# A change to a kernel

A Trainium2 kernel in raw Bass. Each change is traced through the code before it is run; then its result is given, and at the end why.

## The inputs

From the reference program:

~~~python
kernel_name = 'mk_gps_d1_gnn_r8_c3a2b9'
~~~

The reference program's inputs, by name, type and shape:

~~~text
x: float32 [384, 1024]
src: int32 [6144]
dst: int32 [6144]
edge_type_5: int32 [6144]
L0_gnn_edge_type_weights: float32 [4]
L0_gnn_wq: float32 [1024, 1024]
L0_gnn_bq: float32 [1024]
L0_gnn_wk: float32 [1024, 1024]
L0_gnn_bk: float32 [1024]
L0_gnn_wv: float32 [1024, 1024]
L0_gnn_bv: float32 [1024]
L0_gnn_wiq: float32 [1024, 1024]
L0_gnn_biq: float32 [1024]
L0_gnn_wik: float32 [1024, 1024]
L0_gnn_bik: float32 [1024]
L0_gnn_wiv: float32 [1024, 1024]
L0_gnn_biv: float32 [1024]
L0_gnn_wo: float32 [1024, 1024]
L0_gnn_bo: float32 [1024]
L0_mix_Wq: float32 [1024, 1024]
L0_mix_Wk: float32 [1024, 1024]
L0_mix_Wv: float32 [1024, 1024]
L0_mix_Wo: float32 [1024, 1024]
L0_mix_Wf: float32 [256, 64]
L0_ffn_Wr: float32 [1024, 8]
L0_ffn_br: float32 [8]
L0_ffn_W1: float32 [8, 1024, 2048]
L0_ffn_b1: float32 [8, 2048]
L0_ffn_W2: float32 [8, 2048, 1024]
L0_ffn_b2: float32 [8, 1024]
~~~

## The kernel

This version passes the check below. Parts that the changes do not touch are left out, as marked.

~~~python
from contextlib import ExitStack
import concourse.bass as bass
from concourse import mybir
F32 = mybir.dt.float32
F32R = mybir.dt.float32r
BF16 = mybir.dt.bfloat16
I32 = mybir.dt.int32
U32 = mybir.dt.uint32
ALU = mybir.AluOpType
ACT = mybir.ActivationFunctionType
AX = mybir.AxisListType
P = 128
N = 384
NT = N // P
DM = 1024
KT = DM // P
H = 16
HD = DM // H
FD = 256
E = 6144
EB = 3
ET = E // P // EB
NE = 8
DF = 2048
FT = DF // P
SLOTS = P
ROUNDS = -(-N // SLOTS)
MORE = 1 + (ROUNDS - 1) * NE
EPS = 1e-5
NEG = -1e30
SCALE = HD ** -0.5
PIECE = KT * P
UNIT = 2 * PIECE
RAW = 4
TURN = 2 * RAW
SPLIT = 4
AHEAD = 3
BANKS = 4
TURNS = 11
C = N
LAYER_PIECES = TURNS * TURN
PAIRS = TURN
T_V, V2, T_Q, Q2, T_K, K2, OUT = (PAIRS + 2 * TURN + i * TURN for i in range(7))
WIDE = {k for first, count in ((0, 4), (V2, 4), (OUT, 8)) for k in range(first, first + 2 * count, 2)}
EDGE_AT = [T_V + 6, T_V + 7, *range(V2, T_Q, 2), *range(T_Q, T_K + 2)]
EDGE_SLOT = {k: s for s, k in enumerate(EDGE_AT)}
UNITS = 16
F_TURNS = UNITS // RAW
F_PIECES = 2 * UNITS
FIRST2 = 4
MIX_AT = FIRST2 + 1
WO = OUT + TURN
UP = 3
EDGE_STEPS = 26
MASK_STEPS = 14
PRE = 4
def build(nc, x, edges, etw, bias, wall, wf, wr, br, wffn, bffn, yrows, out):
    rows = yrows
    y_dram = nc.dram_tensor("y_rows", (NE * C, DM), F32, kind="Internal").ap()
    b_dram = nc.dram_tensor("b_dram", (3, NE * 3 * KT, P), BF16, kind="Internal").ap()
    with ExitStack() as ctx:
        def sb(name, shape, dt=F32):
            return ctx.enter_context(nc.sbuf_tensor(name, shape, dt))
        def sem(name):
            return ctx.enter_context(nc.semaphore(name))
        bank = [ctx.enter_context(nc.psum_tensor(f"bank{i}", [P, 512], F32)) for i in range(2 * BANKS)]
# ... lines 67 to 187 left out
        gp_full = sem("gp_full")
        gp_act = sem("gp_act")
        gp_dve = sem("gp_dve")
        hi_copy = sem("hi_copy")
        a_ready = sem("a_ready")
        wf_split = sem("wf_split")
        qk_hi = sem("qk_hi")
# ... lines 195 to 265 left out
        pick2_ready = sem("pick2_ready")
        biased = sem("biased")
        x_in = sem("x_in")
        x_turned = sem("x_turned")
        x_hi = sem("x_hi")
        x_lo = sem("x_lo")
        h_copied = sem("h_copied")
        h_turned = sem("h_turned")
# ... lines 274 to 284 left out
        def gp_bank(name, i):
            return bank[BANKS + gp[name, i] % BANKS]
        def gp_take(eng, name, i):
            n = gp[name, i] - BANKS
            if n >= 0:
                eng.wait_ge(gp_act if gp_by[n] == "act" else gp_dve, gp_by[:n + 1].count(gp_by[n]))
        def gp_wait(eng, name, i):
            eng.wait_ge(gp_full, gp[name, i] + 1)
# ... lines 293 to 300 left out
        def width(k):
            return 2 if k in WIDE else 1
        def ahead(k):
            before = starts[starts.index(k) - 1] if k else 0
            return [n for n in starts if before < n + width(n) - SPLIT <= k]
        def part(k):
            return raw[:, (k // 2) % RAW, (k % 2) * PIECE:(k % 2 + width(k)) * PIECE]
        def ring(m, k):
            return m[:, k % SPLIT:k % SPLIT + width(k), :].rearrange("p a n -> p (a n)")
        def take(eng, n):
# ... lines 311 to 316 left out
            elif n in (2, 3):
                eng.wait_ge(gp_dve, gp_by[:gp["feat", 4 * H - 6 + n] + 1].count("dve"))
            elif n == 6:
                eng.wait_ge(kv_ready, H)
# ... lines 321 to 328 left out
        def ring_bank(n):
            j = n - (K2 - V2 + 2 * NT)
            if j >= 0:
                return proj_bank[j % 2]
            return bank[2 + n] if n < 4 else bank[(2 + n) % 4]
        def feature(h, i):
            b = gp_bank("feat", 4 * h + i)
            if i < 2:
                return qf[h % 2][:, i, :], b[:, 0:N]
            if i == 2:
                return kf[h % 2][:, 0:2, :], b[:, :].rearrange("p (t f) -> p t f", t=2)
            return kf[h % 2][:, 2, :], b[:, 0:FD]
# ... lines 341 to 382 left out
            def unit(g, u, e):
                sp.wait_ge(lo_done, g * F_PIECES + LAYER_PIECES + 2 * u + 2)
                dst = raw[:, u % RAW, :].rearrange("p (j n) -> p j n", j=4)
                if u < 8:
                    for i in range(2):
                        src = wffn[bass.ds(e * UNITS + u // 2 * 2 + i, 1)].rearrange("a p (f h n) -> (a p) f h n", f=2, h=2)
                        sp.dma_start(dst[:, 2 * i:2 * i + 2, :], src[:, :, u % 2, :]).then_inc(raw_in[u % RAW], 16)
                else:
                    src = wffn[bass.ds(e * UNITS + u // 4 * 4, 4)].rearrange("j p (q n) -> p j q n", q=4)
                    sp.dma_start(dst, src[:, :, u % 4, :]).then_inc(raw_in[u % RAW], 32)
            def expert(g, e, e_next, row):
                for u in range(PRE, UNITS):
                    unit(g, u, e)
                    if u == UNITS // 2 and row is not None:
                        sp.wait_ge(x_turned, 2 * g + 2)
                        sp.wait_ge(scattered, 16 * 2 * NT)
                        sp.dma_start(x_slot, rows[bass.ds(row, SLOTS), :]).then_inc(x_in, 16)
                if e_next is not None:
                    for u in range(PRE):
                        unit(g + 1, u, e_next)
# ... lines 403 to 429 left out
        def _(pool):
# ... lines 431 to 465 left out
            def expert(g, e):
                pool.wait_ge(biased, g + 1)
                pool.tensor_copy(pick[:, :], picks[:, bass.ds(e, 1)].to_broadcast([P, P])).then_inc(pick_ready, 1)
            for h in range(H + 4):
# ... lines 470 to 496 left out
            def split2_lo(c):
                for m in range(2):
                    pool.wait_ge(qk_hi, 2 * KT + 2 * c + m + 1)
                    pool.tensor_tensor(qk2[:, m, 1, :], dense[:, m * KT + c, :], qk2[:, m, 0, :].bitcast(F32), ALU.subtract)\
                        .then_inc(qk_lo, 1)
            def mo_low(kh, n):
                pool.wait_ge(mo_hi, n)
                hi_, lo_ = mo_s[kh]
                pool.tensor_tensor(lo_, moT[:, 4 * kh:4 * kh + 4, :], hi_.bitcast(F32), ALU.subtract).then_inc(mo_lo, 1)
            mo_low(1, 1)
            split2_lo(0)
# ... lines 508 to 546 left out
        def _(act):
            seq = [0]
            def link(ins):
                seq[0] += 1
                ins.then_inc(act_seq, 1)
                act.wait_ge(act_seq, seq[0])
            def hi(k):
                if k % 2 == 0:
                    act.wait_ge(raw_in[(k // 2) % RAW], (k // TURN + 1) * 32)
                act.wait_ge(used, k + width(k))
                act.activation(ring(whi, k), part(k), ACT.Copy).then_inc(hi_done, width(k))
            def v_out(o):
                for t in range(NT):
                    if t < NT - 1:
                        act.wait_ge(v_full, (NT - 1) * o + t + 1)
                    else:
                        act.wait_ge(used, 4 * o + 4 + SPLIT)
                    act.activation(v_tok[:, t, H // 2 * o:H // 2 * (o + 1), 0:HD],
                                   bank[NT * o + t][:, :].rearrange("p (h d) -> p h d", d=HD), ACT.Copy).then_inc(v_done, 1)
            def qk_high(c, m):
                if c >= 2:
                    act.wait_ge(gp_full, gp["feat", 8 * (c - 2) + 7] + 1)
                act.wait_ge(used, PAIRS + 2 * c + m + 1 + SPLIT)
                act.activation(qk[c % 2][:, m, 0, :], bank[2 + m][:, 0:N], ACT.Copy).then_inc(qk_hi, 1)
            def t_high(first, n, j, b):
                act.wait_ge(used, first + j + 1 + SPLIT)
                act.activation(T_hi[:, j, :], ring_bank(n)[:, 0:N], ACT.Identity,
                               bias=biases[:, b * KT + j:b * KT + j + 1]).then_inc(t_hi_done, 1)
# ... lines 575 to 608 left out
            def kv_high(g):
                own, other = (slice(HD * (p % 2), HD * (p % 2) + HD) for p in (g, g + 1))
                b = bank[0][:, 0:2 * (HD + 1)].rearrange("p (f d) -> p f d", f=2)
                act.wait_ge(kv_full, g + 1)
                if g >= 2:
                    act.wait_ge(mix_full, g - 1)
                act.activation(kv[g % 2][:, 0, :, own], b[:, :, 0:HD], ACT.Copy)
                act.activation(kv[g % 2][:, 0, :, other], b[:, :, HD:HD + 1].to_broadcast([P, 2, HD]), ACT.Copy).then_inc(kv_hi, 1)
# ... lines 617 to 630 left out
            for h in range(H + 2):
# ... lines 632 to 642 left out
                if h < H:
                    features(h)
            def mo_high(kh):
                act.activation(mo_s[kh][0], moT[:, 4 * kh:4 * kh + 4, :], ACT.Copy).then_inc(mo_hi, 1)
            def split2_hi(c):
                if c >= 1:
                    act.wait_ge(sc_full, NT * 2 * c)
                act.wait_ge(evicted, 4 * KT + c + 1)
                for m in range(2):
                    act.activation(qk2[:, m, 0, :], dense[:, m * KT + c, :], ACT.Copy).then_inc(qk_hi, 1)
# ... lines 653 to 722 left out
                if h < H:
                    act.wait_ge(inv_ready, h + 1)
                    for t in range(1, NT):
                        i = 76 + 16 * (h % 2) + t
                        last = act.activation(prob[h % 2][:, t, :], prob[h % 2][:, t, :], ACT.Copy, scale=small[:, i:i + 1])
                    last.then_inc(prob_act, 1)
            def x2_copy(c):
                act.wait_ge(x2_turned, c + 1)
                act.activation(dense[:, c, :], bank[(0, 1, 3, 7)[c % 4]][:, 0:N], ACT.Copy).then_inc(x2_out, 1)
            def hi_f(g, u):
                act.wait_ge(raw_in[u % RAW], g * F_TURNS * 32 + (TURNS * 32 + (u // RAW + 1) * 32))
                act.wait_ge(used, g * F_PIECES + LAYER_PIECES + SPLIT + 2 * (u - UP))
                act.activation(hi_ring[u % RAW], raw[:, u % RAW, :], ACT.Copy).then_inc(hi_done, 2)
            for k in starts[starts.index(WO) + 1:]:
                for n in ahead(k):
                    hi(n)
            act.wait_ge(used, LAYER_PIECES - 2 + SPLIT)
            hi_f(0, 0)
            for c in range(KT // 2):
                x2_copy(c)
            act.activation(small[:, 156:157], ident[:, 0:1], ACT.Sqrt)
            for c in range(KT // 2, KT):
                x2_copy(c)
            act.wait_ge(var_ready, 2)
            act.activation(small[:, 8:8 + NT], small[:, 4:4 + NT], ACT.Sqrt).then_inc(std_ready, 1)
            act.wait_ge(used, LAYER_PIECES + SPLIT)
            hi_f(0, 1)
            act.wait_ge(nm_ready, 1)
            for t in range(NT):
                act.activation(mo_t[:, t, :], x_tok[:, t, :], ACT.Identity, bias=small[:, 148 + t:149 + t], scale=small[:, t:t + 1]).then_inc(xl_ready, 1)
            hi_f(0, 2)
            def x_high(p):
                for j in range(2):
                    act.wait_ge(x_turned, 2 * p + j + 1)
                    act.activation(xt[:, 4 * j:4 * j + 4, 0, :], bank[6 + j][:, :].rearrange("p (k c) -> p k c", k=4), ACT.Copy).then_inc(x_hi, 1)
            def h_copy(g, b):
                act.wait_ge(used, g * F_PIECES + LAYER_PIECES + SPLIT + 4 * b + 4)
                act.activation(h_row[:, b % 2, :], bank[b % 2][:, :], ACT.Copy).then_inc(h_copied, 1)
            def h_high(g, b):
                act.wait_ge(h_turned, 4 * g + b + 1)
                act.activation(hid[:, 4 * b:4 * b + 4, 0, :], bank[4 + b % 2][:, :].rearrange("p (k c) -> p k c", k=4), ACT.Relu).then_inc(h_hi, 1)
            def y_copy(g, i):
                act.wait_ge(used, g * F_PIECES + LAYER_PIECES + SPLIT + 24 + 8 * i)
                if i == 0:
                    act.wait_ge(y_in, g * 32 + 32)
                act.activation(y_row[:, i * 512:(i + 1) * 512], bank[2 + i][:, :], ACT.Copy).then_inc(y_copied, 1)
            def y_store(g, i, row):
                y_copy(g, i)
                act.wait_ge(y_copied, 2 * g + i + 3)
                act.dma_start(y_dram[bass.ds(row, SLOTS), i * 512:(i + 1) * 512], y_row[:, i * 512:(i + 1) * 512]).then_inc(y_in, 16)
            def expert(g, row):
                for u in range(UNITS):
                    if u in (2, 4, 6, 8):
                        h_copy(g, u // 2 - 1)
                    if u in (3, 5, 7, 9):
                        h_high(g, u // 2 - 1)
                    if row is None and u == 8:
                        act.wait_ge(y_in, g * 32 + 32)
                        act.wait_ge(g_turned, 1)
                        act.activation(backT, bank[6][:, 0:N].rearrange("p (t n) -> p t n", t=NT), ACT.Copy).then_inc(g_out, 1)
                    if u == 12:
                        if row is None:
                            y_copy(g, 0)
                        else:
                            y_store(g, 0, row)
                    if u == 14 and row is not None:
                        x_high(g + 1)
                    if row is not None or u + UP < UNITS:
                        hi_f(g, u + UP)
                if row is None:
                    y_copy(g, 1)
                else:
                    y_store(g, 1, row)
            act.sem_inc(y_copied, 2)
            act.sem_inc(y_in, 32)
            act.wait_ge(zeroed, 16 * (NE * C // P + NE))
            x_high(0)
            act.wait_ge(cent, 1)
            act.activation(rt[:, 1], rt[:, 0], ACT.Exp).then_inc(rexp, 1)
            with act.Fori(0, NE) as g:
                expert(g, g * C)
            act.wait_ge(busy_ready, 4)
            busiest = act.value_load(extra[0:1, 0:1], min_val=0, max_val=NE - 1)
            more = act.value_load(over[0:1, 0:1], min_val=0, max_val=1)
            with act.If(more > 0):
                expert(NE, busiest * C + SLOTS)
                for r in range(1, ROUNDS):
                    with act.Fori(0, NE) as e:
                        expert(r * NE + e + 1, e * C + r * SLOTS)
            expert(more * MORE + NE, None)
        @block.tensor
        def _(pe):
            def piece(k, dst, rhs_hi, rhs_lo, half=None):
                if half != 1:
                    pe.wait_ge(lo_done, k + 1 + TURN)
                w_hi = ring(whi, k).rearrange("p (c o) -> p c o", c=KT)
                w_lo = ring(wlo, k).rearrange("p (c o) -> p c o", c=KT)
                for c in range(KT) if half is None else range(4 * half, 4 * half + 4):
                    pe.matmul(dst, w_hi[:, c, :], rhs_hi[:, c, :], start=(c == 0), stop=False)
                    pe.matmul(dst, w_hi[:, c, :], rhs_lo[:, c, :], start=False, stop=False)
                    last = pe.matmul(dst, w_lo[:, c, :], rhs_hi[:, c, :], start=False, stop=(c == KT - 1))
                if half != 0:
                    last.then_inc(used, 1)
            def wide(k, t, dst, x_hi, x_lo, first, last, chunks=range(4)):
                pe.wait_ge(lo_done, k + 2 + TURN)
                w_hi = ring(whi, k).rearrange("p (j c n) -> p c j n", j=4, c=4)
                w_lo = ring(wlo, k).rearrange("p (j c n) -> p c j n", j=4, c=4)
                out4 = dst[:, :].rearrange("p (j n) -> p j n", j=4)
                tok = slice(t * P, (t + 1) * P)
                for c in chunks:
                    pe.matmul(out4, x_hi[:, c, tok], w_hi[:, c, :, :], start=(first and c == 0), stop=False)
                    pe.matmul(out4, x_hi[:, c, tok], w_lo[:, c, :, :], start=False, stop=False)
                    ins = pe.matmul(out4, x_lo[:, c, tok], w_hi[:, c, :, :], start=False, stop=(last and c == 3))
                return ins
            pe.sem_inc(used, SPLIT)
            pe.wait_ge(consts, 6)
            pe.wait_ge(xn_ready, NT)
            for i in range(KT):
                gp_take(pe, "xnT", i)
                for t in range(NT):
                    last = pe.transpose(gp_bank("xnT", i)[:, t * P:(t + 1) * P], mo_t[:, t, i * P:(i + 1) * P], ident[:, :])
                last.then_inc(gp_full, 1)
            pe.wait_ge(a_ready, KT)
            for k in range(0, PAIRS, 2):
                o, kh = k // 4, k // 2 % 2
                for t in range(NT):
                    if k == 4 and t == 0:
                        pe.wait_ge(b_copied, 6)
                        pe.wait_ge(csum_ready, 1)
                    ins = wide(k, t, bank[NT * o + t], A_hi[:, 4 * kh:4 * kh + 4], A_lo[:, 4 * kh:4 * kh + 4], kh == 0, kh == 1)
                    if t < NT - 1 and kh == 1:
                        ins.then_inc(v_full, 1)
                ins.then_inc(used, 2)
                if k == 0:
                    pe.wait_ge(b_parts, 8)
                    for n in range(3):
                        for i in range(2):
                            w = min(P, NE * 3 * KT - i * P)
                            r = 2 * n + i
                            last = pe.transpose(bank[3 + r // 4][0:w, r % 4 * P:(r % 4 + 1) * P], b_part[n][:, i * P:i * P + w], ident[:, :])
                    last.then_inc(b_turned, 1)
                if k == 2:
                    pe.wait_ge(bo_ready, 1)
                    pe.wait_ge(ones_ready, 1)
                    for j in range(KT):
                        last = pe.matmul(bank[5][:, 0:NE], ones32, wr_sb[:, j, :], start=(j == 0), stop=(j == KT - 1))
                    last.then_inc(csum_full, 1)
                    for j in range(KT):
                        last = pe.matmul(bank[6 + j // 4][:, j % 4 * P:(j % 4 + 1) * P], ones32, bo_diag[:, j, :], start=True, stop=True)
                    last.then_inc(bo_full, 1)
            pe.wait_ge(v_done, NT)
            piece(PAIRS, bank[2][:, 0:N], A_hi, A_lo)
            pe.wait_ge(v_done, 2 * NT)
            piece(PAIRS + 1, bank[3][:, 0:N], A_hi, A_lo)
            pe.wait_ge(wf_split, 2)
            pe.wait_ge(bo_added, 1)
            for h in range(H + 2):
                k = PAIRS + 2 + h
                if h >= 2:
                    g = h - 2
                    pe.wait_ge(kv_ready, g + 1)
                    if g >= 1:
                        pe.wait_ge(mix_done, g)
                    pe.wait_ge(qf_lo, g + 1)
                    for n, (kv_part, q_part) in enumerate(((0, 0), (0, 1), (1, 0))):
                        for f in range(2):
                            last = pe.matmul(bank[1][:, 0:N], kv[g % 2][:, kv_part, f, :], qf_s[g % 2][:, q_part, f, :],
                                             start=(n == 0 and f == 0), stop=(n == 2 and f == 1))
                    last.then_inc(mix_full, 1)
                if k < T_V:
                    pe.wait_ge(qk_lo, h + 1)
                    piece(k, bank[2 + h % 2][:, 0:N], A_hi, A_lo)
                else:
                    take(pe, k - T_V)
                    piece(k, ring_bank(k - T_V)[:, 0:N], A_hi, A_lo)
                if 1 <= h <= H:
                    g = h - 1
                    pe.wait_ge(feat_done, 4 * g + 4)
                    if g >= 1:
                        pe.wait_ge(kv_ready, g)
                    for f in range(2):
                        for t in range(NT):
                            last = pe.matmul(bank[0][:, f * (HD + 1):(f + 1) * (HD + 1)], kf[g % 2][:, t, f * P:(f + 1) * P],
                                             v_tok[:, t, g, :], start=(t == 0), stop=(t == NT - 1))
                    last.then_inc(kv_full, 1)
                if h < H:
                    lo = HD * (h % 2)
                    pe.wait_ge(qk_lo, 2 * (h // 2) + 2)
                    for i in range(4):
                        gp_take(pe, "feat", 4 * h + i)
                        b = gp_bank("feat", 4 * h + i)
                        q, kk = (qk[h // 2 % 2][lo:lo + HD, m] for m in range(2))
                        w = wf_s[lo:lo + HD]
                        for n, (x_part, w_part) in enumerate(((0, 0), (0, 1), (1, 0))):
                            if i < 2:
                                last = pe.matmul(b[:, 0:N], w[:, w_part, i * P:(i + 1) * P], q[:, x_part, :], start=(n == 0), stop=(n == 2))
                        for t in range(0, 2) if i == 2 else range(2, 3) if i == 3 else ():
                            for n, (x_part, w_part) in enumerate(((0, 0), (0, 1), (1, 0))):
                                last = pe.matmul(b[:, (t % 2) * FD:(t % 2 + 1) * FD], kk[:, x_part, t * P:(t + 1) * P],
                                                 w[:, w_part, :], start=(n == 0), stop=(n == 2))
                        last.then_inc(gp_full, 1)
            def edge_slot(s):
                m, j = s // 8, s % 8
                if s == 0:
                    pe.wait_ge(edge_consts, 4)
                    pe.wait_ge(evicted, 4)
                    pe.wait_ge(gp_dve, gp_by[:gp["feat", 4 * H - 1] + 1].count("dve"))
                    for t in range(NT):
                        pe.matmul(bank[BANKS + t][:, 0:N], zero16[:, 0:P], zero16, start=True, stop=True)
                if j < 4:
                    pe.wait_ge(kb_ready, m * 4 + j + 1)
                    if m + j:
                        pe.wait_ge(edup_done, m * EDGE_STEPS + (8 + 4 * j if j else 0))
                    for i in range(4):
                        last = pe.transpose(bank[7][:, i * P:(i + 1) * P], kb[:, i, :], ident[:, :])
                    last.then_inc(ekey_turned, 1)
                else:
                    pe.wait_ge(hots_ready, m * 4 + j - 3)
                    for i in range(4):
                        for t in range(NT):
                            last = pe.matmul(bank[BANKS + t][:, 0:N], hot_s[j % 2][:, i, t * P:(t + 1) * P], hot_d[j % 2][:, i, :],
                                             start=False, stop=True, skip_group_check=True)
                    last.then_inc(hots_used, 1)
            for k in starts:
                if k < PAIRS + 2 + H + 2 or k >= K2 + FIRST2:
                    continue
                if V2 <= k < T_Q:
                    o, kh = (k - V2) // 4, (k - V2) // 2 % 2
                    for t in range(NT):
                        n = KT + NT * o + t
                        if kh == 0:
                            take(pe, n)
                        if k == V2 and t == 0:
                            pe.wait_ge(evicted, KT)
                        ins = wide(k, t, ring_bank(n), T_hi[:, 4 * kh:4 * kh + 4], T_lo[:, 4 * kh:4 * kh + 4], kh == 0, kh == 1)
                        if t < NT - 1 and kh == 1:
                            ins.then_inc(v2_full, 1)
                    ins.then_inc(used, 2)
                else:
                    n = k - T_V if k < V2 else k - V2 + 2 * NT
                    take(pe, n)
                    if k == Q2 or k == K2:
                        pe.wait_ge(evicted, k - V2)
                    if k == K2:
                        pe.wait_ge(mask_read, NT)
                    piece(k, ring_bank(n)[:, 0:N], *((A_hi, A_lo) if k < V2 or T_Q <= k < Q2 or T_K <= k < K2 else (T_hi, T_lo)))
                if k in EDGE_SLOT:
                    edge_slot(EDGE_SLOT[k])
            def mix_tile(i, half):
                j, t = divmod(i, NT)
                o, kh = j % 2, j // 2
                if half == 0:
                    if i >= 2:
# ... lines 976 to 978 left out
                    pe.wait_ge(mo_lo, 2)
                ins = wide(OUT + 2 * j, t, proj_bank[i % 2], *mo_s[kh], True, True, range(2 * half, 2 * half + 2))
                if half == 1:
                    if t < NT - 1:
# ... lines 983 to 985 left out
            def wo_tile(m, t):
                o, kh = m % 2, m // 2
                ins = wide(WO + 2 * m, t, bank[BANKS * o + t], T_hi[:, 4 * kh:4 * kh + 4], T_lo[:, 4 * kh:4 * kh + 4], kh == 0, kh == 1)
                if t == NT - 1:
                    ins.then_inc(used, 2)
                elif kh == 1:
                    ins.then_inc(x2_full, 1)
            def fill(h, half):
# ... lines 994 to 1009 left out
                    lo = HD * (h % 2)
                    q, kk = (qk2[lo:lo + HD, m] for m in range(2))
                    pe.wait_ge(qk_lo, 2 * KT + 2 * (h // 2) + 2)
                    for t in range(NT):
                        if h >= 1:
                            pe.wait_ge(sc_done, NT * (h - 1) + t + 1)
                        for n, (q_part, k_part) in enumerate(((0, 0), (0, 1), (1, 0))):
                            last = pe.matmul(sc_bank[t][:, 0:N], q[:, q_part, t * P:(t + 1) * P], kk[:, k_part, :],
                                             start=(n == 0), stop=(n == 2))
                        last.then_inc(sc_full, 1)
                fill(h, 0)
                if h >= 2:
                    g = h - 2
                    pe.wait_ge(pt_lo, NT * g + NT)
                    pe.wait_ge(v_lo, g + 1)
                    if g >= 1:
                        pe.wait_ge(av_sum, g)
                    for part_ in range(2):
                        for t in range(NT):
                            last = pe.matmul(av_bank[:, 0:N], v_s[:, t, :, :].rearrange("p a d -> p (a d)"), probT[:, part_, t, :],
                                             start=(part_ == 0 and t == 0), stop=(part_ == 1 and t == NT - 1))
                    last.then_inc(av_full, 1)
                if 1 <= h <= H:
                    g = h - 1
                    pe.wait_ge(prob_ready, g + 1)
                    pe.wait_ge(prob_act, g + 1)
                    for mt in range(NT):
                        if mt == NT - 1:
                            fill(h, 1)
                            pe.wait_ge(pt_lo, NT * g + 1)
                        for t in range(NT):
                            last = pe.transpose(pt_bank[mt][:, t * P:(t + 1) * P], prob[g % 2][:, t, mt * P:(mt + 1) * P], ident[:, :])
                        last.then_inc(pt_full, 1)
                else:
                    fill(h, 1)
            def turn_x2(chunks, tiles):
                for c in chunks:
                    b = bank[(0, 1, 3, 7)[c % 4]]
                    if c >= KT // 2 and 0 in tiles:
                        pe.wait_ge(x2_out, c - KT // 2 + 1)
                    for t in tiles:
                        ins = pe.transpose(b[:, t * P:(t + 1) * P], x_tok[:, t, c * P:(c + 1) * P], ident[:, :])
                    if NT - 1 in tiles:
                        ins.then_inc(x2_turned, 1)
            def score(chunks):
                for c in chunks:
                    pe.wait_ge(x2_out, c + 1)
                    for t in range(NT):
                        ins = pe.matmul(bank[2][:, t * NE:(t + 1) * NE], dense[:, c, t * P:(t + 1) * P], wr_sb[:, c, :],
                                        start=False, stop=True, skip_group_check=True)
                return ins
            wo_tile(0, NT - 1)
            for m in range(1, 4):
                if m == 1:
                    pe.wait_ge(pt_lo, NT * H)
                    pe.wait_ge(av_sum, H)
                if m == 2:
                    pe.wait_ge(av_done, KT)
                for t in range(NT):
                    wo_tile(m, t)
                    if m == 3 and t == 0:
                        pe.wait_ge(x2_added, NT)
                        turn_x2(range(KT // 2), range(NT))
                        pe.matmul(bank[2][:, 0:NT * NE], zero16[:, 0:P], zero16[:, 0:NT * NE], start=True, stop=True)
                    if m == 3 and t == 1:
                        score(range(KT // 2))
            for t in range(NT):
                pe.wait_ge(x2_added, NT + t + 1)
                turn_x2(range(KT // 2, KT), (t,))
            score(range(KT // 2, KT)).then_inc(logits, 1)
            pe.wait_ge(sel_ready, 1)
            for t in range(NT + 1):
                r = bank[5][:, t * NE:(t + 1) * NE]
                if t < NT:
                    pe.matmul(r, ones16[:, :], base16[:, :], start=True, stop=False)
                for s in range(min(t + 1, NT)):
                    last = pe.matmul(r, (later16 if s == t else ones16)[:, :], sel16[:, s, :], start=(t == NT and s == 0), stop=(s == min(t, NT - 1)))
            last.then_inc(ranked, 1)
            pe.wait_ge(hot0_ready, 1)
            pe.wait_ge(xl_ready, NT)
            for j in range(2):
                for k in range(4):
                    for t in range(NT):
                        last = pe.matmul(bank[6 + j][:, k * P:(k + 1) * P], mo_t[:, t, (4 * j + k) * P:(4 * j + k + 1) * P], hot0[:, t, :],
                                         start=(t == 0), stop=(t == NT - 1))
                last.then_inc(x_turned, 1)
            def turn_x(p):
                pe.wait_ge(x_in, 16 * p)
                for j in range(2):
                    for k in range(4):
                        last = pe.transpose(bank[6 + j][:, k * P:(k + 1) * P], x_slot[:, (4 * j + k) * P:(4 * j + k + 1) * P], ident[:, :])
                    last.then_inc(x_turned, 1)
            def turn_h(g, b):
                pe.wait_ge(h_copied, 4 * g + b + 1)
                if b >= 2:
                    pe.wait_ge(h_lo, 4 * g + b - 1)
                for k in range(4):
                    last = pe.transpose(bank[4 + b % 2][:, k * P:(k + 1) * P], h_row[:, b % 2, k * P:(k + 1) * P], ident[:, :])
                last.then_inc(h_turned, 1)
            def bias_row(b, col, final):
                return pe.matmul(bank[b][:, :], pick2 if final else pick[:, :], b16[:, col:col + 512], start=True, stop=False)
            def unit(g, u, b, lhs, final):
                pe.wait_ge(lo_done, g * F_PIECES + LAYER_PIECES + TURN + 2 * u + 2)
                w_hi, w_lo = (m[u % RAW].rearrange("p (j c n) -> p c j n", j=4, c=4) for m in (hi_ring, lo_ring))
                for c in range(4):
                    for n, (x_part, w) in enumerate(((0, w_hi), (0, w_lo), (1, w_hi))):
                        last = pe.matmul(bank[b][:, :].rearrange("p (j n) -> p j n", j=4), lhs[:, c, x_part, :], w[:, c, :, :],
                                         start=False, stop=(final and c == 3 and n == 2))
                last.then_inc(used, 2)
            def combine(g, i):
                pe.wait_ge(y_copied, 2 * g + i + 3)
                for t in range(NT):
                    pe.matmul(bank[(0, 1, 4, 5, 6, 7)[NT * i + t]][:, :], backT[:, t, :], y_row[:, i * 512:(i + 1) * 512],
                              start=True, stop=True).then_inc(comb_full, 1)
            def expert(g, final):
                pe.wait_ge(x_lo, 2 * g + 2)
                if final:
                    pe.wait_ge(pick2_ready, 1)
                else:
                    pe.wait_ge(pick_ready, g + 1)
                if final:
                    pe.wait_ge(g_ready, 1)
                    for t in range(NT):
                        last = pe.transpose(bank[6][:, t * P:(t + 1) * P], back[:, t, :], ident[:, :])
                    last.then_inc(g_turned, 1)
                for b in range(4):
                    bias_row(b % 2, 512 * b, final)
                    unit(g, 2 * b, b % 2, xt[:, 0:4], False)
                    if b >= 1:
                        turn_h(g, b - 1)
                    unit(g, 2 * b + 1, b % 2, xt[:, 4:8], True)
                for i in range(2):
                    pe.wait_ge(y_copied, 2 * g + i + 1)
                    ins = bias_row(2 + i, DF + 512 * i, final)
                    if i == 1:
                        ins.then_inc(biased, 1)
                    for q in range(4):
                        if i == 0:
                            pe.wait_ge(h_lo, 4 * g + q + 1)
                        unit(g, 8 + 4 * i + q, 2 + i, hid[:, 4 * q:4 * q + 4], q == 3)
                        if i == 0 and q == 0:
                            turn_h(g, 3)
                        if i == 1 and q == 0 and not final:
                            turn_x(g + 1)
                        if i == 1 and q == 1 and final:
                            pe.wait_ge(g_out, 1)
                            combine(g, 0)
                if final:
                    combine(g, 1)
            pe.sem_inc(biased, 1)
            pe.wait_ge(b_in, 16)
            with pe.Fori(0, NE) as g:
                expert(g, False)
            pe.wait_ge(busy_ready, 4)
            more = pe.value_load(over[0:1, 0:1], min_val=0, max_val=1)
            with pe.If(more > 0):
                with pe.Fori(NE, NE + MORE) as g:
                    expert(g, False)
            expert(more * MORE + NE, True)
        @block.vector
        def _(dve):
            seq = [0]
            def link(ins):
                seq[0] += 1
                ins.then_inc(dve_seq, 1)
                dve.wait_ge(dve_seq, seq[0])
            dve.sem_inc(lo_done, TURN)
            def lo(k):
                dve.wait_ge(hi_done, k + width(k))
                dve.tensor_tensor(ring(wlo, k), part(k), ring(whi, k).bitcast(F32), ALU.subtract).then_inc(lo_done, width(k))
            mv = small[:, 12:12 + 2 * NT].rearrange("p (t a) -> p t a", a=2)
            st = small[:, 96:96 + 12 * NT].rearrange("p (t a b) -> p t a b", a=2, b=6)
            def inverse_std(n):
                for t in range(NT):
                    last = dve.bn_aggr(mv[:, t, :], st[:, t, :, :].rearrange("p a b -> p (a b)"))
                link(last)
                dve.tensor_scalar(small[:, 4:4 + NT], mv[:, :, 1], EPS, None, ALU.add).then_inc(var_ready, 1)
                dve.wait_ge(std_ready, n + 1)
                r = small[:, 0:NT]
                v = small[:, 4:4 + NT]
                w = small[:, 8:8 + NT]
                link(dve.reciprocal(r, w))
                link(dve.tensor_tensor(w, r, r, ALU.mult))
                link(dve.tensor_tensor(w, w, v, ALU.mult))
                link(dve.tensor_scalar(w, w, -0.5, 1.5, ALU.mult, ALU.add))
                link(dve.tensor_tensor(r, r, w, ALU.mult))
            for t in range(NT):
                dve.wait_ge(in_x[t], 16)
                for a in range(2):
                    last = dve.bn_stats(st[:, t, a, :], x_tok[:, t, a * 512:(a + 1) * 512])
            link(last)
            inverse_std(0)
            for t in range(NT):
                dve.tensor_scalar(mo_t[:, t, :], x_tok[:, t, :], mv[:, t, 0:1], small[:, t:t + 1], ALU.subtract, ALU.mult).then_inc(xn_ready, 1)
            lo(0)
            for i in range(KT):
                dve.wait_ge(hi_copy, i + 1)
                dve.tensor_tensor(A_lo[:, i, :], gp_bank("xnT", i)[:, 0:N], A_hi[:, i, :].bitcast(F32), ALU.subtract)\
                   .then_inc(gp_dve, 1)
            dve.wait_ge(gp_dve, KT)
            dve.sem_inc(a_ready, KT)
            lo(2)
            dve.wait_ge(consts, 14)
            dve.wait_ge(in_small, 16 * 7)
            dve.tensor_tensor(bo_diag, ident[:, :].rearrange("p (a n) -> p a n", a=1).to_broadcast([P, KT, P]),
                              biases[:, 6 * KT:7 * KT].rearrange("p (j a) -> p j a", a=1).to_broadcast([P, KT, P]), ALU.mult).then_inc(bo_ready, 1)
            dve.wait_ge(wf_split, 1)
            dve.tensor_tensor(wf_s[:, 1, :], wf_sb[:, :], wf_s[:, 0, :].bitcast(F32), ALU.subtract).then_inc(wf_split, 1)
            neg, ab, ln = small[:, 32:36], small[:, 36:40], small[:, 44:48]
            link(dve.tensor_scalar(neg, etw_sb[:, :], -1.0, None, ALU.mult))
            dve.tensor_tensor(ab, neg, etw_sb[:, :], ALU.max).then_inc(sp_abs, 1)
            pos_w = small[:, 132:136]
            link(dve.tensor_scalar(pos_w, etw_sb[:, :], 0.0, None, ALU.max))
            for own in range(2):
                for side in range(2):
                    dve.tensor_copy(biv2[HD * side:HD * side + HD, :, own], biases[HD * own:HD * own + HD, 5 * KT:6 * KT]).then_inc(biv_ready, 1)
            lo(4)
            dve.wait_ge(csum_full, 1)
            dve.tensor_copy(small[:, 136:144], bank[5][:, 0:NE]).then_inc(csum_ready, 1)
            lo(6)
            dve.wait_ge(bo_full, 1)
            for t in range(NT):
                for o in range(2):
                    r = x_tok[:, t, o * 512:(o + 1) * 512]
                    last = dve.tensor_tensor(r, bank[6 + o][:, :], r, ALU.add)
            last.then_inc(bo_added, 1)
            lo(8)
            lo(9)
            lo(10)
            lo(11)
            def qk_low(c, m):
                dve.wait_ge(qk_hi, 2 * c + m + 1)
                dve.tensor_tensor(qk[c % 2][:, m, 1, :], bank[2 + m][:, 0:N], qk[c % 2][:, m, 0, :].bitcast(F32), ALU.subtract).then_inc(qk_lo, 1)
            def t_low(n, j, b):
                dve.wait_ge(t_hi_done, j + 1 + (0 if n < KT else KT if n < Q2 - V2 + 2 * NT else 2 * KT))
                dve.scalar_tensor_tensor(out=T_lo[:, j, :], in0=ring_bank(n)[:, 0:N], scalar=biases[:, b * KT + j:b * KT + j + 1],
                                         in1=T_hi[:, j, :].bitcast(F32), op0=ALU.add, op1=ALU.subtract).then_inc(evicted, 1)
            qk_low(0, 0)
            lo(12)
            qk_low(0, 1)
            def invert(c, half):
                dve.wait_ge(norm_ready, 2 * c + 2)
                n = norm[:, c % 2, half * N // 2:(half + 1) * N // 2]
                dve.reciprocal(n, n).then_inc(norm_inv, 1)
            for h in range(H + 2):
                k = PAIRS + 2 + h
                for n in ahead(k):
                    lo(n)
                if h >= 2:
                    g = h - 2
                    own, other = (slice(HD * (p % 2), HD * (p % 2) + HD) for p in (g, g + 1))
                    o = bank[1]
                    dve.wait_ge(mix_full, g + 1)
                    if g >= 4:
                        dve.wait_ge(mix_norm, (g - 4) // 2 + 1)
                    dve.tensor_scalar(norm[own, g // 2 % 2, :], o[other, 0:N], 1e-6, None, ALU.add).then_inc(norm_ready, 1)
                    dve.tensor_copy(moT[own, g // 2, :], o[own, 0:N]).then_inc(mix_done, 1)
                if k < T_V:
                    qk_low(h // 2 + 1, h % 2)
                if 1 <= h <= H:
                    g = h - 1
                    own, other = (slice(HD * (p % 2), HD * (p % 2) + HD) for p in (g, g + 1))
                    b = bank[0][:, 0:2 * (HD + 1)].rearrange("p (f d) -> p f d", f=2)
                    dve.wait_ge(kv_hi, g + 1)
                    dve.tensor_tensor(kv[g % 2][:, 1, :, own], b[:, :, 0:HD], kv[g % 2][:, 0, :, own].bitcast(F32), ALU.subtract)
                    dve.tensor_tensor(kv[g % 2][:, 1, :, other], b[:, :, HD:HD + 1].to_broadcast([P, 2, HD]),
                                      kv[g % 2][:, 0, :, other].bitcast(F32), ALU.subtract).then_inc(kv_ready, 1)
                if h < H:
                    for i in range(4):
                        dst, src = feature(h, i)
                        dve.wait_ge(feat_exp, 4 * h + i + 1)
                        dve.scalar_tensor_tensor(out=dst, in0=src, scalar=0.0, in1=dst, op0=ALU.max, op1=ALU.add).then_inc(gp_dve, 1)
                        if i == 1 or i == 3:
                            dve.wait_ge(gp_dve, gp_by[:gp["feat", 4 * h + i] + 1].count("dve"))
                            dve.sem_inc(feat_done, 2)
                if h >= 3:
                    invert((h - 3) // 2, (h - 3) % 2)
                for j in range(3) if h == H else range(3, 4) if h == H + 1 else ():
                    t_low(j, j, 4)
            invert(KT - 1, 1)
            dve.wait_ge(sp_ln, 1)
            link(dve.tensor_tensor(ln, ln, pos_w, ALU.add))
            link(dve.tensor_scalar(ln, ln, 1.0 / SCALE, None, ALU.mult))
            es, ed, ety = ecol[:, 0:ET], ecol[:, ET:2 * ET], ecol[:, 2 * ET:3 * ET]
            steps = [0]
            def edge_step(ins):
                steps[0] += 1
                ins.then_inc(edup_done, 1)
                dve.wait_ge(edup_done, steps[0])
            def edge_keys(m):
                if m == 0:
                    dve.wait_ge(edge_consts, 4)
                    dve.wait_ge(in_edges, 16)
                    dve.wait_ge(b_out, 32)
                else:
                    dve.wait_ge(hots_ready, 4 * m)
                edge_step(dve.tensor_copy(ecol, ecol_i[:, m, :]))
                edge_step(dve.tensor_scalar(ekey, es, float(N), None, ALU.mult))
                edge_step(dve.tensor_tensor(ekey, ekey, ed, ALU.add))
                dve.sem_inc(ekey_ready, 1)
                edge_step(dve.tensor_scalar(eval_, ety, 0.0, 4.0, ALU.is_equal, ALU.mult))
                edge_step(dve.tensor_tensor(eval_, eval_, ety, ALU.add))
                edge_step(dve.tensor_tensor(eval_, eval_, epow, ALU.mult))
                edge_step(dve.tensor_scalar(escale, escale, 2.0 ** (4 * ET), None, ALU.mult))
                edge_step(dve.tensor_scalar(eval_, eval_, escale, None, ALU.mult))
            def evict2(k):
                first, b = (Q2, 1) if k < T_K else (K2, 3)
                dve.wait_ge(used, k + 1 + SPLIT)
                dve.tensor_scalar(dense[:, b // 2 * KT + k - first, :], ring_bank(k - V2 + 2 * NT)[:, 0:N],
                                  biases[:, b * KT + k - first:b * KT + k - first + 1], None, ALU.add).then_inc(evicted, 1)
            def edge_hots(m, q):
                if 4 * m + q >= 2:
                    dve.wait_ge(hots_used, 4 * m + q - 1)
                for i in range(4):
                    c = 4 * q + i
                    dve.tensor_scalar(hot_s[q % 2][:, i, :], node_iota, es[:, c:c + 1], None, ALU.is_equal)
                    last = dve.tensor_scalar(hot_d[q % 2][:, i, :], node_iota, ed[:, c:c + 1], eval_[:, c:c + 1], ALU.is_equal, ALU.mult)
                last.then_inc(hots_ready, 1)
# ... lines 1328 to 1343 left out
                def step(ins):
                    steps[0] += 1
                    ins.then_inc(mask_steps, 1)
                    dve.wait_ge(mask_steps, m * MASK_STEPS + steps[0])
# ... lines 1348 to 1390 left out
            def low_p(g, t):
                dve.wait_ge(pt_hi, NT * g + t + 1)
                dve.tensor_tensor(probT[:, 1, t, :], pt_bank[t][:, 0:N], probT[:, 0, t, :].bitcast(F32), ALU.subtract).then_inc(pt_lo, 1)
# ... lines 1394 to 1431 left out
            def lo_f(g, u):
                dve.wait_ge(hi_done, g * F_PIECES + LAYER_PIECES + 2 * u + 2)
                dve.tensor_tensor(lo_ring[u % RAW], raw[:, u % RAW, :], hi_ring[u % RAW].bitcast(F32), ALU.subtract)\
                   .then_inc(lo_done, 2)
# ... lines 1436 to 1493 left out
            def x_low(p):
                for j in range(2):
                    dve.wait_ge(x_hi, 2 * p + j + 1)
                    dve.tensor_tensor(xt[:, 4 * j:4 * j + 4, 1, :], bank[6 + j][:, :].rearrange("p (k c) -> p k c", k=4),
                                      xt[:, 4 * j:4 * j + 4, 0, :].bitcast(F32), ALU.subtract).then_inc(x_lo, 1)
            def h_low(g, b):
                dve.wait_ge(h_hi, 4 * g + b + 1)
                dve.scalar_tensor_tensor(out=hid[:, 4 * b:4 * b + 4, 1, :], in0=bank[4 + b % 2][:, :].rearrange("p (k c) -> p k c", k=4), scalar=0.0,
                                         in1=hid[:, 4 * b:4 * b + 4, 0, :].bitcast(F32), op0=ALU.max, op1=ALU.subtract).then_inc(h_lo, 1)
            def add_row(t, c):
                dve.wait_ge(got[2 * t + c], 16)
                link(dve.scalar_tensor_tensor(out=x_tok[:, t, :], in0=yg[2 * t + c], scalar=wgt[:, c, t:t + 1],
                                              in1=x_tok[:, t, :], op0=ALU.mult, op1=ALU.add))
            def expert(g, final):
                for u in range(UNITS):
                    if u in (3, 5, 7, 9):
                        h_low(g, u // 2 - 1)
                    if u == 14 and not final:
                        x_low(g + 1)
                    if final and u + UP == UNITS - 1:
                        for i in range(NT):
                            add_row(i // 2, i % 2)
                    if not final or u + UP < UNITS:
                        lo_f(g, u + UP)
# ... lines 1518 to 1570 left out
def kernel(**inputs):
# ... lines 1572 to 1575 left out
    def pieces(w):
        return w.reshape(KT, P, KT, P).transpose(0, 3, 2, 1).reshape(KT, P, PIECE)
    def units(p):
        return p.reshape(-1, 2, P, PIECE).transpose(0, 2, 1, 3).reshape(-1, P, UNIT)
    def columns(v):
        return v.reshape(-1, P).T
# ... lines 1582 to 1603 left out
    aps = {k[3:]: nc.dram_tensor(k, v.shape, mybir.dt.from_np(v.dtype), kind="ExternalInput").ap() for k, v in arrays.items()}
    yrows = nc.dram_tensor("yrows", (NE * C, DM), F32, kind="Internal").ap()
    out = nc.dram_tensor("out", (NT, P, DM), F32, kind="ExternalOutput").ap()
# ... lines 1607 to 1610 left out
~~~

## The check

Each version is built for the chip and then run in the instruction-level simulator with its race detector on. The run must end, and the outputs must be finite and agree with the reference within bounds. A version can fail by a data race, a semaphore race, a deadlock, NaN or inf, wrong values, a read of memory that it has not written, or a refusal by the build. The simulator fills memory that was never written with NaN and refuses most reads of bytes that still belong to an earlier tile. The race detector takes semaphore waits and drains, with what follows from them, as order. Queue order serves between TensorE's matmuls and transposes, except in the row-tile case below; on another engine it does not order a compute instruction's write after an earlier compute instruction's read, whatever the distance. It also counts as data races, when nothing orders them, two engines on one PSUM bank and 32-partition quadrant, reads included; two matmuls from different row tiles of one tiling mode into one bank and quadrant; and two Pool instructions in which different Q7 cores both read or both write the same 16 partitions, the cores being counted from each operand's start partition. A wait on an engine's compute instruction covers its earlier compute instructions. Most reads of SBUF or PSUM bytes last written under another tensor's name are refused, padding included.

## Change 1, to the kernel above

~~~diff
--- before.py
+++ after.py
@@ -842,9 +842,9 @@
                 for t in range(NT):
                     last = pe.transpose(gp_bank("xnT", i)[:, t * P:(t + 1) * P], mo_t[:, t, i * P:(i + 1) * P], ident[:, :])
                 last.then_inc(gp_full, 1)
-            pe.wait_ge(a_ready, KT)
             for k in range(0, PAIRS, 2):
                 o, kh = k // 4, k // 2 % 2
+                pe.wait_ge(a_ready, kh + 1)
                 for t in range(NT):
                     if k == 4 and t == 0:
                         pe.wait_ge(b_copied, 6)
@@ -1206,8 +1206,9 @@
                 dve.wait_ge(hi_copy, i + 1)
                 dve.tensor_tensor(A_lo[:, i, :], gp_bank("xnT", i)[:, 0:N], A_hi[:, i, :].bitcast(F32), ALU.subtract)\
                    .then_inc(gp_dve, 1)
-            dve.wait_ge(gp_dve, KT)
-            dve.sem_inc(a_ready, KT)
+                if i % 4 == 3:
+                    dve.wait_ge(gp_dve, i + 1)
+                    dve.sem_inc(a_ready, 1)
             lo(2)
             dve.wait_ge(consts, 14)
             dve.wait_ge(in_small, 16 * 7)
~~~

### Trace

1. Hunks in order.
 - PE: `pe.wait_ge(a_ready, KT)` before the V loop is removed. `pe.wait_ge(a_ready, kh + 1)` is added in each trip k = 0, 2, ..., 10. It touches semaphore `a_ready`, the reads of `A_hi`/`A_lo`, and whatever follows in the loop (banks 0 to 7).
 - DVE: the wait on `gp_dve` for KT and the single `sem_inc(a_ready, KT)` are removed. After i = 3 and i = 7 DVE now waits `gp_dve` for 4 and 8 and adds 1 to `a_ready`, so the total is 2 instead of 8.

2. Do the counts meet? KT = 8. `a_ready` goes 0, 1, 2, both increments from DVE in order. PE waits for 1 at k = 0, 2 at k = 2, 1 at k = 4, 2 at k = 6, and so on. All are reachable. DVE's wait for `gp_dve` 4 needs only its own four subtractions, so it ends. No other printed line waits on `a_ready`, and none clears it. This step shows neither a hang nor an ambiguous wait.

3. Are the operands of `wide` complete? At k = 0, kh = 0, the matmuls read `A_hi[:, 0:4]` and `A_lo[:, 0:4]`. DVE waited `hi_copy` up to 4 before subtraction 3, and `gp_dve` 4 covers the low parts of chunks 0 to 3. At k = 2, kh = 1, chunks 4 to 7 need `a_ready` 2, which follows `gp_dve` 8. At k = 4 the first half is long complete. The operand reads close on these waits. The Trainium skill ("VectorE: DVE Perf Modes") says the DRAIN after every DVE op does not make a same-engine read-after-write safe; the semaphore waits kept here supply the order that PE's reads need.

4. What else did the removed wait cover? It also told PE that DVE had finished reading every xnT bank. `gp_bank` is `bank[BANKS + gp[name, i] % BANKS]`. The printed `gp_dve` count of KT for the eight xnT subtractions fits xnT taking places 0 to 7, so i = 0 to 3 use banks 4 to 7 and i = 4 to 7 use banks 4 to 7 again. The take before i = 4 waits for the consumer of place 0. The consumer of place 4, again in bank 4, is waited for by none of the xnT takes, since i = 7 looks back only to place 3.

5. Which banks does PE write before `a_ready` 2? At k = 0, o = 0, so `wide` writes banks 0, 1 and 2, clear of xnT. After it comes `if k == 0:` with `pe.wait_ge(b_parts, 8)` and transposes into `bank[3 + r // 4]`, r = 2n + i. r = 0 to 3 goes to bank 3. r = 4 and 5, from n = 2, go to bank 4: r = 4 on 128 rows, columns 0 to 127; r = 5 on 64 rows (192 - 128), columns 128 to 255. Bank 4 then holds xnT chunk 4, columns 0 to 383.

6. Does something else order DVE's read of chunk 4 before that write? DVE's reader is `dve.tensor_tensor(A_lo[:, i, :], gp_bank("xnT", i)[:, 0:N], ...)` with i = 4, after the new `a_ready` increment at i = 3. `wide(0)` waits `lo_done` for 10, which is the initial 8 plus `lo(0)`, issued before the xnT loop. `b_parts` is not incremented in the DVE code printed from its start to this loop. Its producer is in omitted code, so a hidden dependency there cannot be excluded. Even an ACT producer placed after its high copies would order only ACT's reads, not DVE's later subtraction. No printed edge orders DVE's i = 4 read before the transposes.

7. Consequence: PE writes bank 4 while DVE may read it, in the same quadrants and the same columns. The Trainium skill (PSUM page) states that TensorE writing and VectorE reading one bank and quadrant at once collide without arbitration. Overwritten chunk 4 could also spoil `A_lo`, but the unordered pair comes first.

8. Remaining places: the k = 2 tail writes banks 5, 6 and 7 after PE has waited for `a_ready` 2, hence after all xnT reads. k = 4 writes banks 3, 4 and 5 after the same wait, since PE waits in order. These close.

9. Weighing: counts and operand reads hold. The early bias transposes into bank 4 lost their only printed order against DVE's read of xnT chunk 4. The forecast is a data race on bank 4 between PE's r = 4 transpose and DVE's i = 4 subtraction. The remaining doubt is the unseen producer of `b_parts`.

Verdict before the run: it fails with a data race (chance of passing: 10 in 100).

### Result

The version failed with a data race.

~~~text
PsumBankConflict: PSUM bank conflict (core 0): PE WRITE(bank4) and the earlier Activation READ(bank4) both use PSUM bank 4, partitions 0-31, and nothing orders them: the earlier instruction is Activation instruction #7 and engine PE is only synchronized with Activation instructions through #6.
Prior Instruction I-1744 : ACT Activation wait:S[gp_full]>=5 out=[dt.float32r@a_all_set+1536:[[6144, 128], [1, 384]]] in=[dt.float32@bank4_set:[[512, 128], [1, 384]], 0, 1, 0] func=ActivationFunctionType.Copy  update:S[hi_copy]++1
Current Instruction I-3693 :  PE Matmult out=[dt.float32@bank4_set:[[512, 128], [1, 128]]] in=[dt.float32@ident_set:[[128, 128], [1, 128]], dt.float32@dense_set+2432:[[9216, 128], [1, 128]]] start_tensor_calc=True stop_tensor_calc=True is_transpose=True tile_size=(128, 128) tile_position=(0, 0) 
~~~

## Trying a fix

Steps 5 to 7 found the bank 4 write. The message pairs PE's Matmult I-3693 with another reader of chunk 4: Activation I-1744 (`gp_full` >= 5, `a_all_set`+1536 = 4 * 384). PE's removed wait covered both readers; `a_ready` 2 before the `b_part` transposes restores that.

~~~diff
--- before.py
+++ after.py
@@ -856,4 +856,5 @@
                 if k == 0:
                     pe.wait_ge(b_parts, 8)
+                    pe.wait_ge(a_ready, 2)
                     for n in range(3):
                         for i in range(2):
~~~

DVE raises `a_ready` to 2 after `hi_copy` 8 and `gp_dve` 8, so both readers of every xnT bank precede the transposes, while `wide(0)` still starts on count 1. PE issued all xnT transposes beforehand, so the wait adds no cycle. The remaining risk is a left-out waiter that still expects `a_ready` to reach KT, or an order in left-out lines that rested on the later start. Neither is visible, so a pass is likely. Chance of passing: 88 in 100.

The patched version passed the check.

The pass confirms that count 2 of `a_ready` before the transposes restores the lost order; the patched version was not run on a chip. It cures the fault and keeps the early start of `wide` at k = 0. It gives up the overlap of the `b_part` transposes with the readers of chunks 4 to 7. It orders slightly more than bank 4 alone needs, since r = 0 to 3 write bank 3. The forecast's left-out waiter on KT did not show.

## Why change 1 failed

The rule is in the message and in the Trainium skill's PSUM page: a TensorE write to a bank and quadrant at the same time as another engine's read of it collides, and the hardware does not arbitrate, so the two must be ordered. Before the change, `pe.wait_ge(a_ready, KT)` protected the transposes, since the count rose only after `gp_dve` 8 and each subtraction first waits on `hi_copy`.

On a chip the copy could return wrong data or read overwritten columns; whether the timing would meet is not run.

The trace in hindsight. Steps 4 to 6 decided it: place 4 reuses bank 4, r = 4 writes it, and the first count proves only four chunks. One detail is false: step 1 lists trips k = 0, 2, ..., 10, and step 2's "and so on" follows it, but `PAIRS = TURN` is 8, so the loop runs k = 0, 2, 4 and 6. Nothing in the argument rests on the extra trips. The trace centred on DVE's subtraction, whereas the message names ACT's high copy of the same chunk, which step 6 touched only in passing. The doubt over the unseen `b_parts` producer is settled for both: the message shows no order of PE after that copy, and since DVE's subtraction 4 itself waits for it through `hi_copy` 5, an edge from the subtraction would have covered ACT too. Step 4 rested on inferred places 0 to 7; the bank in the message agrees. Steps 3 and 8 hold, and the patched version's pass bears out step 2's finding that the counts meet.

To carry over. When one full wait is split into partial counts, list every PSUM bank the waiting engine writes before the last count, side work inside the loop included, and check that each earlier access of another engine to those banks is ordered before the write, by the smaller count or by another wait. The same check applies to any SBUF bytes that the full wait covered.
